# A change to a kernel

A Trainium2 kernel in raw Bass for eight cores. Each change is traced through the code before it is run; then its result is given, and at the end why.

## The inputs

From the reference program:

~~~python
kernel_name = 'mk_sandwich_d1_jaxref_1024_6cb6ac'
def setup_inputs(seed: int = 0):
    np.random.seed(seed)
    _w = jnp.asarray
    def _L0_attn_setup():
        import jax, jax.numpy as jnp
        import numpy as np
        EMB, HEADS, HIDDEN = (1024, 16, 64)
        BS, N = (2, 2048)
        key = jax.random.key(seed)
        ks = jax.random.split(key, 7)
        s_in = 1.0 / np.sqrt(EMB)
        s_u = 1.0 / np.sqrt(HEADS * HIDDEN)
        return {'x': jax.random.normal(ks[0], (BS, N, EMB), dtype=jnp.float32), 'w_q': jax.random.uniform(ks[1], (EMB, HEADS * HIDDEN), jnp.float32, -s_in, s_in), 'w_k': jax.random.uniform(ks[2], (EMB, HEADS * HIDDEN), jnp.float32, -s_in, s_in), 'w_v': jax.random.uniform(ks[3], (EMB, HEADS * HIDDEN), jnp.float32, -s_in, s_in), 'w_u': jax.random.uniform(ks[4], (HEADS * HIDDEN, EMB), jnp.float32, -s_u, s_u), 'b_u': jax.random.uniform(ks[5], (EMB,), jnp.float32, -s_u, s_u)}
    _L0_attn_in = _L0_attn_setup()
    def _L0_ffn_setup():
        import jax, jax.numpy as jnp
        import numpy as np
        from jax import lax
        T, B, I, M, O = (256, 64, 1024, 1024, 1024)
        def _xavier(key, shape):
            fan_out, fan_in = shape
            limit = float(np.sqrt(6.0 / (fan_in + fan_out)))
            return jax.random.uniform(key, shape, jnp.float32, -limit, limit)
        key = jax.random.key(seed)
        ks = jax.random.split(key, 9)
        x = jax.random.normal(ks[0], (T, B, I), jnp.float32)
        return {'x': x, 'wf': _xavier(ks[1], (M, I)), 'uf': _xavier(ks[2], (M, M)), 'bf': jnp.zeros((M,), jnp.float32), 'wi': _xavier(ks[3], (M, I)), 'ui': _xavier(ks[4], (M, M)), 'bi': jnp.zeros((M,), jnp.float32), 'wc': _xavier(ks[5], (M, I)), 'uc': _xavier(ks[6], (M, M)), 'bc': jnp.zeros((M,), jnp.float32), 'wo': _xavier(ks[7], (O, I)), 'uo': _xavier(ks[8], (O, M)), 'bo': jnp.zeros((O,), jnp.float32), 'in_c': jnp.zeros((M,), jnp.float32)}
    _L0_ffn_in = _L0_ffn_setup()
    _d = {
        "L0_attn_x": _L0_attn_in["x"],
        "L0_attn_w_q": _L0_attn_in["w_q"],
        "L0_attn_w_k": _L0_attn_in["w_k"],
        "L0_attn_w_v": _L0_attn_in["w_v"],
        "L0_attn_w_u": _L0_attn_in["w_u"],
        "L0_attn_b_u": _L0_attn_in["b_u"],
        "L0_ffn_wf": _L0_ffn_in["wf"],
        "L0_ffn_uf": _L0_ffn_in["uf"],
        "L0_ffn_bf": _L0_ffn_in["bf"],
        "L0_ffn_wi": _L0_ffn_in["wi"],
        "L0_ffn_ui": _L0_ffn_in["ui"],
        "L0_ffn_bi": _L0_ffn_in["bi"],
        "L0_ffn_wc": _L0_ffn_in["wc"],
        "L0_ffn_uc": _L0_ffn_in["uc"],
        "L0_ffn_bc": _L0_ffn_in["bc"],
        "L0_ffn_wo": _L0_ffn_in["wo"],
        "L0_ffn_uo": _L0_ffn_in["uo"],
        "L0_ffn_bo": _L0_ffn_in["bo"],
        "L0_ffn_in_c": _L0_ffn_in["in_c"],
    }
    _x0 = _d["L0_attn_x"]
    _d["L0_attn_x"] = jax.random.normal(jax.random.fold_in(jax.random.key(seed), 1), (16, 2048, 1024), dtype=_x0.dtype)
    del _x0
    return _d
~~~

## The kernel

This version passes the check below. Parts that the changes do not touch are left out, as marked.

~~~python
import math
import numpy as np
import ml_dtypes
import concourse.bass as bass
import concourse.mybir as mybir
from concourse.bass_utils import run_bass_kernel_spmd
F32 = mybir.dt.float32
BF16 = mybir.dt.bfloat16
I32 = mybir.dt.int32
AF = mybir.ActivationFunctionType
ALU = mybir.AluOpType
NCORES = 8
SEQ = 2048
D = 1024
NB = 16
NT = 16
# ... lines 17 to 20 left out
KVS = 64 * NB
LAG = 2
NZ = 16 * NB
NEX = 3
U0 = KVS - 16
UGAP = 10
UPRE = 3
END = U0 + UGAP * UPRE + 6
NU = 2 * NT
# ... lines 30 to 37 left out
FFN = ("wu", "wf", "wi", "wc", "uf", "ui", "uc", "uo", "wo")
def sub3(a, off, d1, d2):
    return bass.AP(a.tensor, a.offset + off, [[a.ap[0][0], a.ap[0][1]], d1, d2])
def sub4(a, off, d1, d2, d3):
    return bass.AP(a.tensor, a.offset + off, [[a.ap[0][0], a.ap[0][1]], d1, d2, d3])
def build_program():
# ... lines 44 to 55 left out
    bu_d = din("bu", [1, D])
# ... lines 57 to 59 left out
    bo_d = din("bo", [1, D])
# ... lines 61 to 63 left out
    ffnb = {n: dint(n + "_b", [128, 8192], BF16) for n in FFN}
# ... lines 65 to 68 left out
    def at(name, cols, dt, off=None, parts=128):
        size = cols * (2 if dt == BF16 else 4)
        if off is None:
            off = top[0]
            top[0] += (size + 31) // 32 * 32
        return nc.alloc_sbuf_tensor_at(name, [parts, cols], dt, offset=off, align_bytes=32).ap()
# ... lines 75 to 103 left out
    xs = [at(f"xs{i}", 1024, F32) for i in range(4)]
    o_lnb = here()
    lnb = [at(f"lnb{i}", 1024, BF16) for i in range(4)]
    identb = at("identb", 128, BF16)
    ones1 = at("ones1", 128, BF16)
# ... lines 109 to 114 stand in the diff
    sd = [at(f"sd{i}", 16, F32) for i in range(3)]
# ... lines 116 to 133 left out
    W = {"wu": at("wu_sb", 8192, BF16, o_b0),
# ... lines 135 to 155 left out
    bu_row = at("bu_row", 1024, BF16, o_pad)
    bo_row = at("bo_row", 1024, BF16, o_qx)
# ... lines 158 to 161 left out
    with ctx:
        E = ctx.enter_context
        def sem(name):
            return E(nc.semaphore(name))
        PA = E(nc.psum_tensor("PA", [128, 2048], F32)).ap()
        PB = E(nc.psum_tensor("PB", [128, 2048], F32)).ap()
        PT = [PA[:, 0:1024], PA[:, 1024:2048], PB[:, 0:1024], PB[:, 1024:2048]]
        SP2 = [PA[:, 0:512], PA[:, 512:1024]]
        T0 = [PB[:, 512 * i:512 * (i + 1)].bitcast(BF16) for i in range(2)]
        TO = PB[:, 1536:2048].bitcast(BF16)
        TL = [PA[:, 1024:1536].bitcast(BF16), PB[:, 1024:1536].bitcast(BF16)]
        KP = [PA[:, 1024:1536], PA[:, 1536:2048]]
        VP = [PB[:, 1024:1536], PB[:, 1536:2048]]
# ... lines 175 to 177 left out
        def done(u, g, j):
            return 14 * u + 7 * g + j + 1
        ALLP = 14 * 64
        def tform(gamma, f):
            return tf[:, 6144 * (gamma % 3) + 2048 * f:6144 * (gamma % 3) + 2048 * (f + 1)]
# ... lines 183 to 192 left out
        def vdest(u, g, half, par):
            return sub4(va[u % 2], 260 * (8 * g + par) + 130 * half, [520, 4], [65, 2], [1, 64])
        def v4(a):
            return sub4(a, 0, [128, 4], [64, 2], [1, 64])
        def k3(a):
            return sub3(a, 0, [128, 4], [1, 128])
        s_setup = sem("s_setup")
# ... lines 200 to 206 stand in the diff
        s_wq = sem("s_wq")
        s_cf = {n: sem("s_cf_" + n) for n in FFN}
# ... lines 209 to 219 left out
        s_st = sem("s_st")
        s_rs = sem("s_rs")
        s_ap = sem("s_ap")
        s_q = sem("s_q")
        s_qe = sem("s_qe")
        s_w = [sem(f"s_w{j}") for j in range(7)]
        s_k = sem("s_k")
        s_v = sem("s_v")
# ... lines 228 to 230 left out
        s_kc = {(h, p): sem(f"s_kc{h}{p}") for h in range(2) for p in range(2)}
        s_vs0 = sem("s_vs0")
        s_vs1 = sem("s_vs1")
        s_vt0 = sem("s_vt0")
# ... lines 235 to 240 stand in the diff
        s_msk = sem("s_msk")
# ... lines 242 to 244 left out
        s_wl = {n: sem("s_wl_" + n) for n in FFN}
# ... lines 246 to 259 left out
        s_l2e = sem("s_l2e")
# ... lines 261 to 281 left out
        def _(sp):
            def load_x(z):
                if z >= 3:
                    sp.wait_ge(s_ap if z < 19 else s_st, z - 2)
                b, j = divmod(z, 16)
                sp.dma_start(out=xs[z % 3], in_=xg[b, 128 * j:128 * (j + 1), :]
                             ).then_inc(s_x[z % 3], 16)
# ... lines 289 to 311 left out
            def store_rq(b):
                sp.wait_ge(s_rs, 4 * b + 4)
                if b >= 1:
                    sp.wait_ge(s_rq[(b - 1) % 2], 16 * ((b - 1) // 2 + 1))
                sp.dma_start(out=bass.AP(qrow.tensor, qrow.offset,
                                         [[qrow.ap[0][0], 1], [16, 16], [1, 16]]),
                             in_=r8[b % 3][0:16, :]).then_inc(s_qr, 16)
# ... lines 319 to 326 left out
            def store_w(u):
                if u == 0:
                    sp.wait_ge(s_ws0, 1)
                    sp.wait_ge(s_wcq[0], 16)
                    sp.dma_start(out=wscr[0], in_=wb).then_inc(s_wst, 16)
                else:
                    sp.wait_ge(s_ws, 4 * u)
                    sp.dma_start(out=wscr[u][:, 0:7168], in_=w2).then_inc(s_wst, 16)
            def load_w(u, j):
                sp.wait_ge(s_v, done(u - 1, 1, j))
                sp.wait_ge(s_wst, 16 * min(u + 1, 4))
                sp.dma_start(out=wb[:, 1024 * j:1024 * (j + 1)],
                             in_=wscr[u % 4][:, 1024 * j:1024 * (j + 1)]).then_inc(s_w[j], 16)
# ... lines 340 to 349 left out
            def load_ffn(name):
                sp.wait_ge(s_cf[name], 64)
                for h in range(2):
                    sp.dma_start(out=W[name][:, 4096 * h:4096 * (h + 1)],
                                 in_=ffnb[name][:, 4096 * h:4096 * (h + 1)]
                                 ).then_inc(s_wl[name], 16)
# ... lines 356 to 395 left out
            for z in range(3, 6):
                load_x(z)
            for G in range(END + 16):
# ... lines 399 to 416 stand in the diff
                if G == 13:
# ... lines 418 to 424 left out
                if G >= 20 and z < NZ:
                    if G % 4 == 0:
                        store_mean(z)
                    if G % 4 == 1:
                        if z + 3 < NZ:
# ... lines 430 to 440 stand in the diff
                        load_w(u, i - 10)
                if i == 0 and 1 <= u - 1 < 64:
                    load_w(u - 1, 6)
# ... lines 444 to 446 left out
                if G == 64 * 15 + 3:
                    sp.wait_ge(s_v, 14 * 60)
                    sp.wait_ge(s_q, 60)
                    load_ffn("wu")
                    load_ffn("wf")
                if A == U0 - 8:
                    sp.wait_ge(s_ap, NZ)
                    load_ofr(0)
                    load_ofr(1)
                if A == U0 + 1:
# ... lines 457 to 468 stand in the diff
                        u_stores(w - 1)
# ... lines 470 to 502 left out
            for i in range(8):
                sp.wait_ge(s_yst[i], 16 * (NU // 8))
        @blk.gpsimd
        def _(gp):
# ... lines 507 to 513 left out
            def chained():
# ... lines 515 to 530 stand in the diff
                gp.tensor_tensor(S3, A11, S3, ALU.subtract).then_inc(s_ws, 1)
                gp.wait_ge(s_ws, 4 * u - 2)
                gp.tensor_tensor(S4, A12, S2, ALU.subtract).then_inc(s_ws, 1)
            def pair_forms(b, p):
                e, o = EO[b % 2]
                g = p // 4
                gamma = 2 * b + g
                if b == 0:
                    gp.wait_ge(s_e0, 2 * p + 2)
                elif g == 1:
                    gp.wait_ge(s_v, done(4 * b - 1, 0, 6))
                elif b >= 2:
                    gp.wait_ge(s_v, done(4 * b - 5, 1, 6))
                else:
                    gp.wait_ge(s_wst, 64)
                b11 = sub3(e, 128 * p, [1024, 4], [1, 128])
                b21 = sub3(e, 4096 + 128 * p, [1024, 4], [1, 128])
                b12 = sub3(o, 128 * p, [1024, 4], [1, 128])
                b22 = sub3(o, 4096 + 128 * p, [1024, 4], [1, 128])
                t1, t2, t4 = (sub3(tform(gamma, f), 128 * (p % 4), [512, 4], [1, 128])
                              for f in range(3))
                chained()
                if b > 0:
                    gp.wait_ge(s_ap, 16 * b + 2 * p + 2)
                chain(gp.tensor_copy(sub3(qx[b % 2], 16 * p, [128, 4], [1, 16]),
                                     sub3(o, 128 * p, [1024, 4], [1, 16])))
                chain(gp.tensor_tensor(t1, b12, b11, ALU.subtract))
                chained()
                chain(gp.tensor_tensor(b12, b22, b12, ALU.subtract))
                chained()
                chain(gp.tensor_tensor(t2, b12, b11, ALU.add))
                chained()
                gp.tensor_tensor(t4, b21, t2, ALU.subtract).then_inc(s_tp, 1)
# ... lines 564 to 571 left out
            for i in range(NEX):
# ... lines 573 to 583 stand in the diff
                gp.wait_ge(s_xt[k], 16 * ((z - 16) // 3 + 1))
                gp.wait_ge(s_bc[z % 4], 16 * ((z - 16) // 4 + 1))
                if b >= 2:
                    gp.wait_ge(s_v, done(4 * b - 5, 1, 6))
                    gp.wait_ge(s_q, 4 * (b - 1))
                x3 = sub3(xt[k], 0, [128, 8], [1, 128])
                gp.tensor_tensor(sub3(EO[b % 2][j % 2], 128 * (j // 2), [1024, 8], [1, 128]), x3,
                                 sub3(bc[z % 4], 0, [0, 8], [1, 128]), ALU.subtract
                                 ).then_inc(s_ap, 1)
            def apply_l2(w):
# ... lines 594 to 596 left out
                gp.tensor_scalar(l2b[w % 2], x1t[w % 2], lrs[w % 2][:, 0:1],
                                 lnmr[w % 2][:, 0:1], ALU.mult, ALU.add).then_inc(s_l2a, 1)
            for z in range(10):
                apply_rows(z)
            for G in range(END + 16):
                A, i = G - 16, G % 16
                if G < 6:
                    apply_rows(10 + G)
                if G in (1, 3, 5, 7):
# ... lines 606 to 612 stand in the diff
                if G in (16, 25):
# ... lines 614 to 627 left out
                if 1 < b <= NB and q == 4:
                    pair_forms(b - 1, 7)
                k = 2 * ((G // 16 - 6) // 3) + (G // 16 - 6) % 3
                if i == 12 and 6 <= G // 16 < 60 and (G // 16 - 6) % 3 != 2 and k < 4 * len(FFN):
                    name, h = FFN[k // 4], k % 4
                    gp.dma_start(out=ffnb[name][:, 2048 * h:2048 * (h + 1)],
# ... lines 634 to 641 stand in the diff
                    if 1 <= w <= UPRE and r == 4:
                        apply_l2(w - 1)
            for t in range(NT):
                for m in range(8):
                    w = UPRE + 2 * t + (m >= 5)
                    if m in (2, 6) and w < NU:
# ... lines 648 to 656 left out
        def _(ve):
# ... lines 658 to 663 left out
            def ln_first(z):
                ve.wait_ge(s_x[z % 3], 16 * (z // 3 + 1))
                chain(ve.bn_stats(bnb[z % 4][:, 0:6], xs[z % 3][:, 0:512]))
            def ln_second(z):
                chain(ve.bn_stats(bnb[z % 4][:, 6:12], xs[z % 3][:, 512:1024]))
            def ln_mean(z):
# ... lines 670 to 678 stand in the diff
                chain(ve.tensor_tensor(S3, A11, S3, ALU.subtract))
                chained()
                ve.tensor_tensor(S4, A12, S2, ALU.subtract).then_inc(s_ws0, 1)
            def pair_forms(p):
                e, o = EO[0]
                ve.wait_ge(s_e0, 2 * p + 2)
                b11 = sub3(e, 128 * p, [1024, 4], [1, 128])
                b21 = sub3(e, 4096 + 128 * p, [1024, 4], [1, 128])
                b12 = sub3(o, 128 * p, [1024, 4], [1, 128])
                b22 = sub3(o, 4096 + 128 * p, [1024, 4], [1, 128])
                t1, t2, t4 = (sub3(tform(0, f), 128 * p, [512, 4], [1, 128]) for f in range(3))
                chain(ve.tensor_copy(sub3(qx[0], 16 * p, [128, 4], [1, 16]),
                                     sub3(o, 128 * p, [1024, 4], [1, 16])))
                chain(ve.tensor_tensor(t1, b12, b11, ALU.subtract))
                chained()
                chain(ve.tensor_tensor(b12, b22, b12, ALU.subtract))
                chained()
                chain(ve.tensor_tensor(t2, b12, b11, ALU.add))
                chained()
                ve.tensor_tensor(t4, b21, t2, ALU.subtract).then_inc(s_tp0, 1)
# ... lines 699 to 705 left out
            def evac_q(u):
                b = u // 4
                ve.wait_ge(s_q, u + 1)
                ve.wait_ge(s_rq[b % 2], 16 * (b // 2 + 1))
                if u == 0:
                    ve.wait_ge(s_setup, SETUP)
# ... lines 712 to 718 stand in the diff
            def full_stats(src, bn, dst):
# ... lines 720 to 802 left out
            def ln_all(z):
                ln_first(z)
                ln_second(z)
                ln_mean(z)
            def mask(A):
# ... lines 808 to 811 left out
                ve.tensor_tensor(diag, diag, sub3(mtab, 48 - zc, [64, 4], [1, 16 + zc]),
# ... lines 813 to 819 stand in the diff
                    ve.tensor_tensor(kdest(u, g, 0, 0), k3(yb), k3(ks), ALU.add
                                     ).then_inc(s_kc[0, 0], 1)
                if j == 4:
                    ve.wait_ge(s_kt0, gamma + 1)
                    ve.wait_ge(s_k, done(u, g, 4))
                    ve.tensor_tensor(kdest(u, g, 1, 1), k3(x), k3(ks), ALU.add
                                     ).then_inc(s_kc[1, 1], 1)
                if j == 5:
                    ve.wait_ge(s_ks1, gamma + 1)
                    ve.wait_ge(s_k, done(u, g, 5))
                    ve.tensor_tensor(kdest(u, g, 0, 1), k3(yb), k3(ks1), ALU.add
# ... lines 831 to 837 stand in the diff
                    ve.tensor_tensor(vdest(u, g, 0, 0), v4(yb), v4(vs), ALU.add
                                     ).then_inc(s_vc[0, 0], 1)
                if j == 4:
                    ve.wait_ge(s_vt0, gamma + 1)
                    ve.wait_ge(s_v, done(u, g, 4))
                    ve.tensor_tensor(vdest(u, g, 1, 1), v4(x), v4(vs), ALU.add
                                     ).then_inc(s_vc[1, 1], 1)
                if j == 5:
                    ve.wait_ge(s_vs1, gamma + 1)
# ... lines 847 to 858 stand in the diff
                if G == 16:
                    ve.wait_ge(s_small, 48)
                if 0 <= a < 64 and i == LAG + 8:
                    normalize(a, 0)
                if 1 <= a <= 64 and i == LAG:
# ... lines 864 to 866 left out
                if G < KVS:
# ... lines 868 to 871 left out
                    for g, j, kv in STEP_PRODUCTS[i]:
                        if kv == "k":
                            read_k(G // 16, g, j)
# ... lines 875 to 882 stand in the diff
                    if r == 0:
# ... lines 884 to 909 left out
            for t in range(NT):
                for m in range(8):
# ... lines 912 to 918 left out
                    t1, t2 = tt[2 * (n % 2):2 * (n % 2) + 2]
# ... lines 920 to 953 left out
        def _(sc):
# ... lines 955 to 974 left out
            def evac_t0(z):
                sc.wait_ge(s_t0, z + 1)
                sc.copy(sub3(EO[0][z % 2], 128 * (z // 2), [1024, 8], [1, 128]),
                        sub3(T0[z % 2], 0, [128, 8], [1, 128])).then_inc(s_e0, 1)
# ... lines 979 to 987 left out
            def evac_l2(w):
# ... lines 989 to 993 left out
                elif t < 2:
                    sc.wait_ge(s_av, U0)
# ... lines 996 to 1002 stand in the diff
                sc.wait_ge(s_act, nact[0])
# ... lines 1004 to 1019 left out
            def shift_x(w):
                p = w % 2
                sc.wait_ge(s_xm[p], 16 * (w // 2 + 1))
                sc.wait_ge(s_urs, w + 1)
# ... lines 1024 to 1030 stand in the diff
                if j == 2:
                    sc.wait_ge(s_k, done(u, g, 2))
                    sc.copy(ks1, x).then_inc(s_ks1, 1)
                if j == 3:
                    sc.wait_ge(s_k, done(u, g, 3))
                    sc.copy(ks, yb).then_inc(s_kt0, 1)
                if j == 6:
# ... lines 1038 to 1044 stand in the diff
                if j == 2:
                    sc.wait_ge(s_v, done(u, g, 2))
                    sc.copy(vs1, x).then_inc(s_vs1, 1)
# ... lines 1048 to 1065 stand in the diff
                if 0 <= A < KVS:
                    vs_ = 16 * i
# ... lines 1068 to 1077 left out
                                      AF.Exp, bias=lnr[A // 64 % 3][:, i:i + 1],
                                      scale=r8[A // 64 % 3][:, i:i + 1]).then_inc(s_exp, 1)
# ... lines 1080 to 1098 stand in the diff
                    if w < UPRE and r == 0:
                        evac_of(w)
                    if w < UPRE and r == 7:
                        u_rs(w)
                    if w < UPRE and r == 8:
# ... lines 1104 to 1110 stand in the diff
                for m in range(8):
                    n = 8 * t + m
# ... lines 1113 to 1119 stand in the diff
                    if m == 0 and w < NU:
                        evac_of(w)
                    if m == 4 and w + 1 < NU:
# ... lines 1123 to 1143 left out
        def _(te):
            def scores(A, pl):
# ... lines 1146 to 1160 left out
                mm = te.matmul(out, kf[a % 2][:, 2048 * pl + 128 * i:2048 * pl + 128 * (i + 1)],
# ... lines 1162 to 1165 left out
            def av(A):
                a, i = divmod(A, 16)
                vs = 16 * i
                te.wait_ge(s_msk, A + 1)
                if i == 0:
                    te.wait_ge(s_sd, 2 * (a // 4) + min(a % 4, 1) + 1)
                if i % 8 < 2:
                    for half in range(2):
                        te.wait_ge(s_vc[half, i % 2], 2 * a + i // 8 + 1)
                for blk in range(i // 8, 2):
                    if i == 0 and a > 0:
                        te.wait_ge(s_nrm, 2 * a - 1 + blk)
                    for hq in range(4):
                        q0 = 256 * hq + 128 * blk
                        mm = te.matmul(PB[:, 512 * blk + 65 * hq:512 * blk + 65 * (hq + 1)],
                                       ex[A % NEX][:, q0:q0 + 128],
                                       va[a % 2][:, 260 * i + 65 * hq:260 * i + 65 * (hq + 1)],
                                       start=(i == 0 and hq == 0), stop=(i == 7 + 8 * blk),
                                       skip_group_check=True)
                mm.then_inc(s_av, 1)
            def operands(u, g, j, kv):
                b, n = divmod(u, 4)
                if g == 0:
# ... lines 1189 to 1195 stand in the diff
                    if j == 0:
                        te.wait_ge(s_ap if b else s_e0, 16 * b + 8 * g + 8)
                    if j == 2 and b + g == 0:
                        te.wait_ge(s_tp0, 4)
                    elif j == 2:
# ... lines 1201 to 1213 stand in the diff
                    te.wait_ge(s_kc[0, 0], gamma + 1)
                if j == 4:
                    te.wait_ge(s_ks1, gamma + 1)
                if j == 5:
                    te.wait_ge(s_kt0, gamma + 1)
                if j == 6:
                    te.wait_ge(s_kc[1, 1], gamma + 1)
                operands(u, g, j, "k")
                for c in range(4):
                    mm = te.matmul(out, wb[:, 1024 * j + 128 * c:1024 * j + 128 * (c + 1)],
                                   form(u, g, j, c), start=(c == 0 and j in (0, 1, 3)),
                                   stop=True, skip_group_check=True)
# ... lines 1226 to 1236 stand in the diff
                    te.wait_ge(s_vc[0, 0], gamma + 1)
                if j == 4:
                    te.wait_ge(s_vs1, gamma + 1)
                if j == 5:
                    te.wait_ge(s_vt0, gamma + 1)
                if j == 6:
                    te.wait_ge(s_vc[1, 1], gamma + 1)
                operands(u, g, j, "v")
                for pp in range(4):
                    for c in range(4):
                        mm = te.matmul(out[:, 128 * pp:128 * (pp + 1)],
# ... lines 1248 to 1257 left out
            def q_quad(u):
                b = u // 4
                e, o = EO[b % 2]
                te.wait_ge(s_kc[0, 1], 2 * u + 2)
# ... lines 1262 to 1265 left out
                for pl in range(2):
                    for par in range(2):
                        for c in range(8):
                            if par == 0 or c >= 4:
                                x = sub3((e, o)[par], 1024 * c, [128, 8], [1, 16])
# ... lines 1271 to 1277 stand in the diff
                mm.then_inc(s_q, 1)
            def transpose_x(z):
                te.wait_ge(s_ap, z + 1)
                if z == 0:
                    te.wait_ge(s_setup, 2)
                if z >= 2:
                    te.wait_ge(s_e0, z - 1)
                for c in range(8):
                    mm = te.transpose(T0[z % 2][:, 128 * c:128 * (c + 1)],
                                      lnb[z % 4][:, 128 * c:128 * (c + 1)], identb)
                mm.then_inc(s_t0, 1)
            def transpose_of(w):
# ... lines 1290 to 1295 left out
                for c in range(8):
                    mm = te.transpose(TO[:, 128 * c:128 * (c + 1)],
                                      ofr[w % 2][:, 128 * c:128 * (c + 1)], identb)
# ... lines 1299 to 1312 stand in the diff
                t, st = divmod(w, 2)
                if dc0 == 0:
# ... lines 1315 to 1324 stand in the diff
                        te.matmul(PT[3][:, 512 * j:512 * (j + 1)],
                                  oft[t % 2][:, 256 * dc + 128 * st:256 * dc + 128 * (st + 1)],
                                  W["wu"][:, 1024 * dc + 512 * j:1024 * dc + 512 * (j + 1)],
                                  start=(dc == 0), stop=False, skip_group_check=True)
                if dc1 == 8:
                    for j in range(2):
                        mm = te.matmul(PT[3][:, 512 * j:512 * (j + 1)], ones1[0:1, :],
                                       bu_row[0:1, 512 * j:512 * (j + 1)],
                                       start=False, stop=True, skip_group_check=True)
                    mm.then_inc(s_u, 1)
            def gate_x(n):
                t, m = divmod(n, 8)
                P = PT[n % 3]
                if m == 0:
                    te.wait_ge(s_l2e, 2 * (t + 1))
                if n == 0:
                    for name in ("wf", "wi", "wc"):
# ... lines 1342 to 1348 stand in the diff
                    te.wait_ge(s_gact, n - 2)
                for gi, name in ((0, "wf"), (1, "wi"), (2, "wc")):
                    for ic in range(8):
                        te.matmul(P[:, 256 * gi:256 * (gi + 1)],
                                  W[name][:, 1024 * ic + 128 * m:1024 * ic + 128 * (m + 1)],
                                  l2[t % NL2][:, 256 * ic:256 * (ic + 1)],
                                  start=(ic == 0 and gi != 1), stop=False, skip_group_check=True)
            def gate_u(n):
                t, m = divmod(n, 8)
                P = PT[n % 3]
                if n == 0:
                    for name in ("uf", "ui", "uc"):
                        te.wait_ge(s_wl[name], 32)
# ... lines 1362 to 1364 left out
                for gi, name in ((0, "uf"), (1, "ui"), (2, "uc")):
                    for jc in range(8):
                        mm = te.matmul(P[:, 256 * gi:256 * (gi + 1)],
                                       W[name][:, 1024 * jc + 128 * m:1024 * jc + 128 * (m + 1)],
                                       cb[t % 2][:, 256 * jc:256 * (jc + 1)],
                                       start=False, stop=(jc == 7), skip_group_check=True)
# ... lines 1371 to 1377 stand in the diff
                u = G // 16
                todo = STEP_PRODUCTS[i] if G < KVS else ()
                if 0 <= A < KVS:
# ... lines 1381 to 1395 stand in the diff
                if A >= U0:
                    w, r = divmod(A - U0, UGAP)
                    if r == 0 and w < UPRE:
# ... lines 1399 to 1405 stand in the diff
                t, m = divmod(n, 8)
# ... lines 1407 to 1413 stand in the diff
                if m == 0 and w < NU:
                    transpose_of(w)
                if m == 4 and w + 1 < NU:
# ... lines 1417 to 1435 left out
            def add_cuo(f):
                st = f % 2
                te.wait_ge(s_cuoe, 2)
                for h in range(2):
                    mm = te.matmul(PT[f % 4][:, 512 * h:512 * (h + 1)], identb,
                                   cuo[st][:, 512 * h:512 * (h + 1)],
                                   start=False, stop=True, skip_group_check=True)
                mm.then_inc(s_wo, 1)
# ... lines 1444 to 1449 stand in the diff
                for mc in range(8):
# ... lines 1451 to 1455 left out
                for h in range(2):
                    mm = te.matmul(PT[2 + st][:, 512 * h:512 * (h + 1)], ones1[0:1, :],
# ... lines 1458 to 1527 left out
~~~

## The check

Each version is built for the chip and then run in the instruction-level simulator with its race detector on. The run must end, and the outputs must be finite and agree with the reference within bounds. A version can fail by a data race, a semaphore race, a deadlock, NaN or inf, wrong values, a read of memory that it has not written, or a refusal by the build. The simulator fills memory that was never written with NaN and refuses most reads of bytes that still belong to an earlier tile.

## Change 1, to the kernel above

~~~diff
--- before.py
+++ after.py
@@ -109,6 +109,7 @@
     mtab = at("mtab", 256, BF16)
     bnb = [at(f"bnb{i}", 12, F32) for i in range(4)]
     mv = [at(f"mv{i}", 32, F32) for i in range(3)]
+    nm = at("nm", 16, F32)
     lv = [at(f"lv{i}", 4, F32) for i in range(2)]
     r8 = [at(f"r8_{i}", 16, F32) for i in range(3)]
     lnr = [at(f"lnr{i}", 16, F32) for i in range(3)]
@@ -200,7 +201,7 @@
         s_small = sem("s_small")
         s_brow = sem("s_brow")
         s_wst = sem("s_wst")
-        s_wc = sem("s_wc")
+        s_wc = [sem(f"s_wc{u}") for u in range(4)]
         s_wcq = [sem(f"s_wcq{u}") for u in range(4)]
         s_ws0 = sem("s_ws0")
         s_ws = sem("s_ws")
@@ -235,6 +236,7 @@
         s_vc = {(h, p): sem(f"s_vc{h}{p}") for h in range(2) for p in range(2)}
         s_pl = sem("s_pl")
         s_tp0 = sem("s_tp0")
+        s_nm = sem("s_nm")
         s_tp = sem("s_tp")
         s_s = sem("s_s")
         s_exp = sem("s_exp")
@@ -399,18 +401,22 @@
                 A, i = G - 16, G % 16
                 a = A // 16
                 u = G // 16 + 1
-                if G < 17:
+                if G < 9 or 14 <= G < 17:
                     load_x(6 + G)
+                if G == 12:
+                    load_x(19)
+                if G == 9:
+                    for z in range(15, 19):
+                        load_x(z)
                 if G == 10:
                     load_xt(16)
                 if 11 <= G < 15:
                     store_mean(5 + G)
                 if 12 <= G < 16:
                     load_mean(4 + G)
-                if G % 64 == 1 and G < KVS:
-                    if G > 1:
-                        store_rq(G // 64)
-                if G % 64 == 2 and G > 2 and G < KVS:
+                if G % 64 == 6 and 6 < G < KVS:
+                    store_rq(G // 64)
+                if G % 64 == 8 and 8 < G < KVS:
                     load_rq(G // 64)
                 if G == 12:
                     store_rq(0)
@@ -430,11 +436,14 @@
                             load_x(z + 3)
                         load_xt(z)
                         load_mean(z)
-                if G == 2:
+                if G == 13:
                     store_w(0)
-                if G in (9, 18, 27):
-                    store_w(G // 9)
-                if u < 64:
+                if G in (13, 18, 27):
+                    store_w((13, 18, 27).index(G) + 1)
+                if G == 13:
+                    for j in range(4):
+                        load_w(1, j)
+                if u < 64 and G not in (9, 11, 12, 13):
                     if i == 9:
                         load_w(u, 0)
                     if i >= 11:
@@ -457,12 +466,6 @@
                     sp.wait_ge(s_ap, NZ)
                     load_xm(0)
                     load_xm(1)
-                    sp.wait_ge(s_v, ALLP)
-                    load_ffn("wi")
-                    load_ffn("wc")
-                    load_ffn("uf")
-                    load_ffn("ui")
-                    load_ffn("uc")
                 if A >= U0:
                     w, r = divmod(A - U0, UGAP)
                     if r == 5 and 1 <= w <= UPRE:
@@ -515,16 +518,16 @@
                 gp.wait_ge(s_pl, npl[0])
             def cast_w(u):
                 dst = wb if u == 0 else w2
-                if u > 0:
+                if u > 1:
                     gp.wait_ge(s_wst, 16 * u)
                 for d0, d1, c0 in ((0, 2048, 0), (4096, 5120, 2048), (6144, 7168, 3072)):
                     gp.dma_start(out=dst[:, d0:d1], in_=wkv_d[u][:, c0:c0 + d1 - d0]
-                                 ).then_inc(s_wc, 16)
+                                 ).then_inc(s_wc[u], 16)
                 gp.dma_start(out=wb[:, 7168:9216] if u == 0 else wscr[u][:, 7168:9216],
                              in_=wq_d[u]).then_inc(s_wcq[u], 16)
             def weight_forms(u):
                 A11, A12, S2, S1, S3, S4, A22 = (w2[:, 1024 * j:1024 * (j + 1)] for j in range(7))
-                gp.wait_ge(s_wc, 48 * (u + 1))
+                gp.wait_ge(s_wc[u], 48)
                 gp.tensor_tensor(S1, S3, A22, ALU.add).then_inc(s_ws, 1)
                 gp.wait_ge(s_ws, 4 * u - 3)
                 gp.tensor_tensor(S2, S1, A11, ALU.subtract).then_inc(s_ws, 1)
@@ -573,11 +576,11 @@
                 ms = gp.memset(ex[i], 0.0)
             ms.then_inc(s_setup, 1)
             def apply_rows(z):
-                gp.wait_ge(s_st, z + 1)
+                gp.wait_ge(s_nm, z + 1)
                 if z >= 4:
                     gp.wait_ge(s_t0, z - 3)
-                gp.tensor_scalar(lnb[z % 4], xs[z % 3], mv[0][:, 2 * z:2 * z + 1], 1.0,
-                                 ALU.subtract, ALU.mult).then_inc(s_ap, 1)
+                gp.tensor_scalar(lnb[z % 4], xs[z % 3], 1.0, nm[:, z:z + 1],
+                                 ALU.mult, ALU.add).then_inc(s_ap, 1)
             def apply_ln(z):
                 b, j = divmod(z, 16)
                 k = (z - 16) % 3
@@ -606,7 +609,7 @@
                     pair_forms(0, 4 + G // 2)
                 if G == 1:
                     cast_w(1)
-                if G == 6:
+                if G == 8:
                     weight_forms(1)
                 if G in (11, 19):
                     cast_w(2 + G // 19)
@@ -634,8 +637,16 @@
                                  in_=ffn_d[name][:, 2048 * h:2048 * (h + 1)]
                                  ).then_inc(s_cf[name], 16)
                 if A == U0 + 1:
-                    gp.wait_ge(s_q, 64)
+                    gp.wait_ge(s_v, ALLP)
+                    for name in ("wi", "wc", "uf", "ui", "uc"):
+                        gp.wait_ge(s_cf[name], 64)
+                        for h in range(2):
+                            gp.dma_start(out=W[name][:, 4096 * h:4096 * (h + 1)],
+                                         in_=ffnb[name][:, 4096 * h:4096 * (h + 1)]
+                                         ).then_inc(s_wl[name], 16)
+                if A == U0 - 2:
                     gp.dma_start(out=bu_row[0:1, :], in_=bu_d).then_inc(s_brow, 16)
+                if A == U0 + 2:
                     gp.dma_start(out=bo_row[0:1, :], in_=bo_d).then_inc(s_brow, 16)
                 if A >= U0:
                     w, r = divmod(A - U0, UGAP)
@@ -670,9 +681,13 @@
                 b, j = divmod(z, 16)
                 chained()
                 ve.bn_aggr(mv[b % 3][:, 2 * j:2 * j + 2], bnb[z % 4]).then_inc(s_st, 1)
+                if z < 16:
+                    ve.wait_ge(s_st, z + 1)
+                    ve.tensor_scalar(nm[:, z:z + 1], mv[0][:, 2 * z:2 * z + 1], -1.0, None,
+                                     ALU.mult).then_inc(s_nm, 1)
             def weight_forms():
                 A11, A12, S2, S1, S3, S4, A22 = (wb[:, 1024 * j:1024 * (j + 1)] for j in range(7))
-                ve.wait_ge(s_wc, 48)
+                ve.wait_ge(s_wc[0], 48)
                 chain(ve.tensor_tensor(S1, S3, A22, ALU.add))
                 chained()
                 chain(ve.tensor_tensor(S2, S1, A11, ALU.subtract))
@@ -712,7 +727,7 @@
                 for h in range(2):
                     r = slice(64 * h, 64 * (h + 1))
                     mm = ve.tensor_tensor(sub4(qb[u % 2][r, :], 512 * h, [256, 2], [16, 16], [1, 16]),
-                                          sub4(KP[u % 2][r, :], 0, [256, 2], [16, 16], [1, 16]),
+                                          sub4(KP[0][r, :], 0, [256, 2], [16, 16], [1, 16]),
                                           sub4(rq[b % 2][r, :], 0, [0, 2], [1, 16], [16, 16]),
                                           ALU.mult)
                 mm.then_inc(s_qe, 1)
@@ -813,7 +828,7 @@
                                  ALU.min).then_inc(s_msk, 1)
             def read_k(u, g, j):
                 gamma = 2 * u + g
-                x, yb = KP[(u + g) % 2], KP[(u + g + 1) % 2]
+                x, yb = KP[g], KP[1 - g]
                 if j == 1:
                     ve.wait_ge(s_ks0, gamma + 1)
                     ve.wait_ge(s_k, done(u, g, 1))
@@ -831,7 +846,7 @@
                                      ).then_inc(s_kc[0, 1], 1)
             def read_v(u, g, j):
                 gamma = 2 * u + g
-                x, yb = VP[(u + g) % 2], VP[(u + g + 1) % 2]
+                x, yb = VP[g], VP[1 - g]
                 if j == 1:
                     ve.wait_ge(s_vs0, gamma + 1)
                     ve.wait_ge(s_v, done(u, g, 1))
@@ -847,12 +862,15 @@
                     ve.wait_ge(s_v, done(u, g, 5))
                     ve.tensor_tensor(vdest(u, g, 0, 1), v4(yb), v4(vs1), ALU.add
                                      ).then_inc(s_vc[0, 1], 1)
-            for z in range(12):
+                if j == 6:
+                    ve.wait_ge(s_v, done(u, g, 6))
+                    ve.tensor_copy(vdest(u, g, 1, 0), v4(x)).then_inc(s_vc[1, 0], 1)
+            for z in range(13):
                 ln_all(z)
-                if z == 6:
+                if z == 4:
                     weight_forms()
-                if z >= 5 and z % 2 == 1:
-                    pair_forms((z - 5) // 2)
+                if 3 <= z < 10 and z % 2 == 1:
+                    pair_forms((z - 3) // 2)
             for G in range(END + 16):
                 A, i = G - 16, G % 16
                 a = A // 16
@@ -875,8 +893,8 @@
                         else:
                             read_v(G // 16, g, j)
                 z, r = 16 + G // 4, G % 4
-                if G < 4:
-                    ln_all(12 + G)
+                if G < 3:
+                    ln_all(13 + G)
                 elif 10 <= G < 14:
                     ln_all(6 + G)
                 elif 20 <= z < NZ:
@@ -996,7 +1014,7 @@
                 else:
                     sc.wait_ge(s_s, n_scores(KVS - 1, 1))
                 sc.copy(sub3(l2[t % NL2], 128 * st, [256, 8], [1, 128]),
-                        sub3(TL[w >= UPRE], 0, [128, 8], [1, 128])).then_inc(s_l2e, 1)
+                        sub3(TL[w >= UPRE - 1], 0, [128, 8], [1, 128])).then_inc(s_l2e, 1)
             def small_chain(inst):
                 nact[0] += 1
                 inst.then_inc(s_act, 1)
@@ -1024,7 +1042,7 @@
                 sc.activation(xmt[p], xmt[p], AF.Identity,
                               bias=unm[p][:, 0:1]).then_inc(s_xsh, 1)
             def snap_k(u, g, j):
-                x, yb = KP[(u + g) % 2], KP[(u + g + 1) % 2]
+                x, yb = KP[g], KP[1 - g]
                 if j == 0:
                     sc.wait_ge(s_k, done(u, g, 0))
                     sc.copy(ks, x).then_inc(s_ks0, 1)
@@ -1038,7 +1056,7 @@
                     sc.wait_ge(s_k, done(u, g, 6))
                     sc.copy(kdest(u, g, 1, 0), k3(x)).then_inc(s_kc[1, 0], 1)
             def snap_v(u, g, j):
-                x, yb = VP[(u + g) % 2], VP[(u + g + 1) % 2]
+                x, yb = VP[g], VP[1 - g]
                 if j == 0:
                     sc.wait_ge(s_v, done(u, g, 0))
                     sc.copy(vs, x).then_inc(s_vs0, 1)
@@ -1048,18 +1066,14 @@
                 if j == 3:
                     sc.wait_ge(s_v, done(u, g, 3))
                     sc.copy(vs, yb).then_inc(s_vt0, 1)
-                if j == 6:
-                    sc.wait_ge(s_v, done(u, g, 6))
-                    sc.copy(vdest(u, g, 1, 0), v4(x)).then_inc(s_vc[1, 0], 1)
             def snap(u, g, j, kv):
                 if kv == "k":
                     snap_k(u, g, j)
                 else:
                     snap_v(u, g, j)
             sc.wait_ge(s_setup, 1)
-            for z in range(12):
-                if z >= 2:
-                    evac_t0(z - 2)
+            for z in range(8):
+                evac_t0(z)
             for G in range(END + 16):
                 A, i = G - 16, G % 16
                 a = A // 16
@@ -1080,19 +1094,19 @@
                 if G < KVS:
                     g, j, kv = STEP_PRODUCTS[i][0]
                     snap(G // 16, g, j, kv)
+                    if G < 8:
+                        evac_t0(8 + G)
                 if 0 <= A < KVS and i < 8:
                     exp_pair(A, 1)
                 if G < KVS and COUNTS[i] == 2:
                     g, j, kv = STEP_PRODUCTS[i][1]
                     snap(G // 16, g, j, kv)
-                if G < 6:
-                    evac_t0(10 + G)
                 if 8 <= G < 12:
                     group_stats(G - 8)
                 if G == 15:
                     group_stats(4)
-                k = (G + 49) // 16
-                if G >= 31 and i == 15 and k < NZ // 4:
+                k = G // 16 + 3
+                if G >= 36 and i == 4 and k < NZ // 4:
                     group_stats(k)
                 if A >= U0:
                     w, r = divmod(A - U0, UGAP)
@@ -1104,7 +1118,7 @@
                         shift_x(w)
                     if 1 <= w <= UPRE and r == 3:
                         l2_rs(w - 1)
-                    if 1 <= w <= UPRE and r == 5:
+                    if 1 <= w < UPRE and r == 5:
                         evac_l2(w - 1)
             sc.wait_ge(s_small, 48)
             for t in range(NT):
@@ -1113,7 +1127,7 @@
                     w = UPRE + 2 * t + (m >= 5)
                     f, i, g = gates[n % 2]
                     P = PT[n % 3]
-                    if m == 0 and t > 0 and w - 1 < NU:
+                    if m == 0 and w - 1 < NU:
                         evac_l2(w - 1)
                     if m == 4 and w < NU:
                         evac_l2(w)
@@ -1189,7 +1203,7 @@
                     if u > 0:
                         te.wait_ge(s_w[j], 16 * u)
                     elif j == 0:
-                        te.wait_ge(s_wc, 48)
+                        te.wait_ge(s_wc[0], 48)
                     elif j == 2:
                         te.wait_ge(s_ws0, 1)
                 if n == 0 and kv == "k":
@@ -1201,13 +1215,13 @@
                         te.wait_ge(s_tp, 8 * b + 4 * g)
             def k_prod(u, g, j):
                 gamma = 2 * u + g
-                out = KP[(u + g + (j in (1, 3, 5))) % 2]
-                if j == 0 and gamma > 0:
-                    te.wait_ge(s_kc[0, 1] if g else s_kc[1, 0], gamma)
-                if j == 1 and g == 1:
+                out = KP[(g + (j in (1, 3, 5))) % 2]
+                if j == 0 and g == 1:
+                    te.wait_ge(s_kc[0, 1], gamma)
+                if j == 0 and g == 0 and u > 0:
+                    te.wait_ge(s_qe, u)
+                if j == 1 and gamma > 0:
                     te.wait_ge(s_kc[1, 0], gamma)
-                if j == 1 and g == 0 and u > 0:
-                    te.wait_ge(s_qe, u)
                 if j == 2:
                     te.wait_ge(s_ks0, gamma + 1)
                 if j == 3:
@@ -1226,11 +1240,11 @@
                 mm.then_inc(s_k, 1)
             def v_prod(u, g, j):
                 gamma = 2 * u + g
-                out = VP[(u + g + (j in (1, 3, 5))) % 2]
+                out = VP[(g + (j in (1, 3, 5))) % 2]
                 if j == 0 and gamma > 0:
-                    te.wait_ge(s_vc[0, 1] if g else s_vc[1, 0], gamma)
+                    te.wait_ge(s_vc[0, 1], gamma)
                 if j == 1 and gamma > 0:
-                    te.wait_ge(s_vc[1, 0] if g else s_vc[0, 1], gamma)
+                    te.wait_ge(s_vc[1, 0], gamma)
                 if j == 2:
                     te.wait_ge(s_vs0, gamma + 1)
                 if j == 3:
@@ -1271,7 +1285,7 @@
                             else:
                                 x = qx[b % 2][:, 128 * c:128 * (c + 1)]
                             col = 7168 + 256 * c + 128 * pl
-                            mm = te.matmul(sub3(KP[u % 2], 256 * pl + 16 * par, [32, 8], [1, 16]),
+                            mm = te.matmul(sub3(KP[0], 256 * pl + 16 * par, [32, 8], [1, 16]),
                                            wb[:, col:col + 128], x,
                                            start=(pl == 0 and par == 0 and c == 0),
                                            stop=True, skip_group_check=True)
@@ -1299,14 +1313,14 @@
                 mm.then_inc(s_tof, 1)
             def transpose_l2(w):
                 te.wait_ge(s_l2a, w + 1)
-                if w < UPRE:
+                if w < UPRE - 1:
                     for c in s_kc.values():
                         te.wait_ge(c, 128)
                     te.wait_ge(s_qe, 64)
                     if w > 0:
                         te.wait_ge(s_l2e, w)
                 for c in range(8):
-                    mm = te.transpose(TL[w >= UPRE][:, 128 * c:128 * (c + 1)],
+                    mm = te.transpose(TL[w >= UPRE - 1][:, 128 * c:128 * (c + 1)],
                                       l2b[w % 2][:, 128 * c:128 * (c + 1)], identb)
                 mm.then_inc(s_t2, 1)
             def u_part(w, dc0, dc1):
@@ -1315,10 +1329,10 @@
                     te.wait_ge(s_oe, w + 1)
                     if w == 0:
                         te.wait_ge(s_wl["wu"], 32)
-                        te.wait_ge(s_brow, 32)
+                        te.wait_ge(s_brow, 16)
                     else:
                         te.wait_ge(s_x1, w)
-                    if w > UPRE:
+                    if w >= UPRE:
                         te.wait_ge(s_l2e, w)
                 for dc in range(dc0, dc1):
                     for j in range(2):
@@ -1342,7 +1356,7 @@
                         te.wait_ge(s_wl[name], 32)
                     te.wait_ge(s_exp, n_scores(KVS - 1, 1))
                 if n == 1:
-                    te.wait_ge(s_l2e, UPRE)
+                    te.wait_ge(s_l2e, UPRE - 1)
                 if n == 2:
                     te.wait_ge(s_nrm, 128)
                 if n >= 3:
@@ -1371,7 +1385,7 @@
                     if gi == 1:
                         mm.then_inc(s_gfi, 1)
                 mm.then_inc(s_gg, 1)
-            for z in range(10):
+            for z in range(8):
                 transpose_x(z)
             for G in range(END + 16):
                 A, i = G - 16, G % 16
@@ -1381,15 +1395,17 @@
                     scores(A, 0)
                     if i >= 8:
                         scores(A, 1)
+                if LAG <= A < KVS + LAG and i == 15:
+                    av(A - LAG)
                 if G < KVS and i == 15:
                     q_quad(u)
                 for g, j, kv in todo[0:1]:
                     product(u, g, j, kv)
-                if G < 6:
-                    transpose_x(10 + G)
+                if G < 8:
+                    transpose_x(8 + G)
                 if 0 <= A < KVS and i < 8:
                     scores(A, 1)
-                if LAG <= A < KVS + LAG:
+                if LAG <= A < KVS + LAG and i != 15:
                     av(A - LAG)
                 for g, j, kv in todo[1:2]:
                     product(u, g, j, kv)
@@ -1399,7 +1415,7 @@
                         transpose_of(w)
                     if 1 <= r < 5 and w < UPRE:
                         u_part(w, 2 * r - 2, 2 * r)
-                    if r == 5 and 1 <= w <= UPRE:
+                    if r == 5 and 1 <= w < UPRE:
                         transpose_l2(w - 1)
             gate_x(0)
             for n in range(NF):
@@ -1407,7 +1423,7 @@
                 w = UPRE + 2 * t + (m >= 5)
                 if n + 1 < NF:
                     gate_x(n + 1)
-                if m == 0 and t > 0 and w - 1 < NU:
+                if m == 0 and w - 1 < NU:
                     transpose_l2(w - 1)
                 if m == 4 and w < NU:
                     transpose_l2(w)
@@ -1444,6 +1460,7 @@
             wo_tile(0)
             wo_tile(1)
             te.wait_ge(s_wl["uo"], 32)
+            te.wait_ge(s_brow, 32)
             te.wait_ge(s_cb, 8 * NT)
             te.wait_ge(s_x1, NU)
             for st in range(2):
~~~

### Trace

1. Hunks in order.
 - Adds `nm` (64 bytes per partition); `s_wc` becomes four semaphores; adds `s_nm`.
 - SP: `load_x(15..18)` at G=9, `load_x(19)` at G=12; `store_rq`/`load_rq` at G%64 = 6 and 8; `store_w(0)`, `store_w(1)` and `load_w(1, 0..3)` at G=13; five FFN loads removed.
 - GpSimd: `cast_w(1)` loses its `s_wst` wait; `apply_rows` adds `nm`; `weight_forms(1)` at G=8; gains the FFN loads at A=U0+1; `bu_row` DMA at U0-2, `bo_row` DMA at U0+2, both on `s_brow`; the `s_q` wait goes.
 - VectorE: computes `nm`; prologue of 13 tiles; KP/VP chosen by g alone; takes v j=6.
 - ScalarE: prologue of 8 evacuations, 8 more at G<8; `group_stats` at i=4; `evac_l2(2)` moved to the tail.
 - TensorE: matching bank waits, `av` before `q_quad` at i=15, `s_brow` wait of 16 at `u_part(0)` and 32 before the output tail, `TL` switches at w=2.

2. Is `nm` written before it is read? `bn_aggr` increments `s_st`; VectorE waits `s_st` at z+1, writes column z, increments `s_nm`; GpSimd waits `s_nm` at z+1. z=0 and z=15 both hold. The result x*1.0 + (-mean) is the old value. Scalar operands of 1.0 and a [P,1] are legal.

3. Does the prologue stall? TensorE transposes 0..7, ScalarE evacuates 0..7, GpSimd applies 0..9. `apply_rows(9)` needs `s_t0` 6. VectorE's `pair_forms(3)` at z=9 needs `s_e0` 8, which `evac_t0(7)` gives. At G=1, `pair_forms(0, 4)` needs `s_e0` 10: `transpose_x(9)` and `evac_t0(9)` are both at G=1, and the tile was applied in the GpSimd prologue. At G=7, p=7 needs 16: tile 15 at G=7, applied at G=5. The g=1 products' step depends on `STEP_PRODUCTS`, which is left out; the `load_w` schedule (j=0 at i=9) puts them around step 8.

4. Loads of x: 6..14 at G=0..8, 15..18 at G=9, 19 at G=12, 20..22 at G=14..16; none is missing. `load_x(18)` waits `s_ap` 16, given at GpSimd G=5. `load_x(19)` waits `s_st` 17, from `ln_all(16)` at VectorE G=10, whose data is loaded at SP G=9.

5. Can SP at G=13 be in a cycle? It needs `s_ws0`, `s_ws` 4 (GpSimd G=8) and `s_v` up to 11. GpSimd at G=11 waits `s_wst` 32 for `cast_w(2)`, and both stores are issued before the `load_w` waits. VectorE through G=13 needs only tile 19, already loaded. `load_w` waits 32, so the store of `wb` has finished reading before the overwrite. `store_w(2)` needs `s_ws` 8, which follows `cast_w(2)`, so no later increment can fill that 32. No cycle on the printed lines.

6. `cast_w(1)` without its wait: the wait once ordered the increments of the shared `s_wc`. With `s_wc[u]`, each semaphore has exactly three DMAs and a wait for 48. The address of `w2` is left out.

7. K banks. For g=0, x=KP[0] and yb=KP[1]; g=1 swaps. g=1 j=0 writes KP[1], last read at j=5: `s_kc[0, 1]` at gamma closes it. j=1 writes KP[0], last read at j=6: `s_kc[1, 0]`. `q_quad` writes KP[0], g=1's yb, behind `s_kc[0, 1]` 2u+2. The next u's j=0 waits `s_qe` u, and j=1 waits `s_kc[1, 0]` 2u. For u=63 the same counts are 126 and 128. `evac_q` reads KP[0], as written.

8. V banks: j=0 waits `s_vc[0, 1]`, j=1 waits `s_vc[1, 0]`, each at gamma. `s_vc[1, 0]` now has one incrementer, VectorE, which calls `read_v` for every v product. Its copy keeps the source and destination shapes of the neighbouring adds. For g=0 it fills va blocks 0..7, while the late `av` at G=16u and 16u+1 reads blocks 14 and 15.

9. `group_stats`: k=5 at G=36, k=7 at G=68, k=63 at G=964. `store_rq(1)` at G=70 waits `s_rs` 8 and `store_rq(15)` is at G=966, each behind its group. Tile 31 has its statistics by G=63. The writers of `s_sd` are left out.

10. Tail. `transpose_l2(2)` uses PB bank 2, which PT[3] shares. `s_l2a` 3 follows the x1 read of `u_part(2)`; `u_part(3)` waits `s_l2e` 3 under `w >= UPRE`. `gate_x(0)` needs `s_l2e` 2 and `gate_x(1)` needs 2, both given by `evac_l2(0)` and `evac_l2(1)`. `gate_x(8)` needs 4, given during t=0.

11. FFN loads on GpSimd wait `s_v` ALLP, so products and their operands are finished. `bo_row` in the qx space follows the same wait, and `q_quad(63)` precedes the last v products in TensorE's order.

12. `s_brow`. At A=U0-2, `gp.dma_start(out=bu_row[0:1, :], in_=bu_d).then_inc(s_brow, 16)`; at A=U0+2 the same for `bo_row`. Between them GpSimd waits on `s_v` and `s_cf` only; nothing waits for `bu_row` to land. TensorE reaches `te.wait_ge(s_brow, 16)` in `u_part(0, ...)` at A=U0+1. Does any line hold the second DMA behind this wait? `s_v` ALLP is reached at G=KVS-1, before `u_part(0)`, so it does not. `apply_l2(0)` would depend on `u_part(0)`, but it comes at w=1, r=4, after U0+2.

13. So both DMAs can be in flight while TensorE waits for 16. The Trainium skill's DMA page says that a semaphore counts engines finishing independently, and that with two DMAs in flight on one semaphore a wait can pass early on the later one's increments. The same page denies FIFO completion on a queue. For example, 10 increments of `bu_row` and 6 of `bo_row` meet the wait. The earlier wait of 32 covered both whole transfers and was sound. The four-step gap and the FFN loads between make early arrival likely in time, but they are not an order. The later wait of 32 is a full count and is sound.

14. Weighing: banks, ring slots and starting order close. The one open fault is the 16 on `s_brow`, which increments of two unordered DMAs can meet. A race detector should report it even when timing gives right values. The hidden addresses of `w2` and `o_pad` remain lesser doubts. The forecast is a semaphore race at `u_part(0)`.

Verdict before the run: it fails with a semaphore race (chance of passing: 24 in 100).

### Result

The version failed with a semaphore race.

~~~text
SemaphoreRace: Pool (I-7625) increments semaphore 102:s_brow from 16 to 32 and is not ordered after PE (I-60370)'s wait for it >= 16, which can be met by Pool (I-7608) (incremented it to 16) and also by this update: on hardware the wait may pass after either.
~~~

## Trying a fix

Step 13 found this: I-7625 is the `bo_row` DMA (16 to 32), I-7608 the `bu_row` DMA, I-60370 the wait for 16 in `u_part(0)`. The later DMA must follow that wait; `s_u` 1, raised by `u_part(0)`'s last matmul, supplies this without another semaphore.

~~~diff
--- before.py
+++ after.py
@@ -648,4 +648,5 @@
                     gp.dma_start(out=bu_row[0:1, :], in_=bu_d).then_inc(s_brow, 16)
                 if A == U0 + 2:
+                    gp.wait_ge(s_u, 1)
                     gp.dma_start(out=bo_row[0:1, :], in_=bo_d).then_inc(s_brow, 16)
                 if A >= U0:
~~~

TensorE passes its wait for 16 before the matmul that raises `s_u`, so the second increment now follows it. The final wait of 32 stays full. The new risk is a cycle: GpSimd stops at U0+2 until TensorE ends U0+4. Its next printed work, `apply_l2(0)`, comes at U0+14 and is not needed before then. The hidden place of `o_pad`, now written at U0-2, could still hold a second fault. Chance of passing: 80 in 100.

The patched version passed the check.

The run confirms that `s_u` 1 sets the `bo_row` load behind TensorE's wait without a deadlock, and that `o_pad` hid no reported fault; the patched version was not run on a chip. The patch cures the fault. It gives up issuing the `bo_row` load beside `u_part(0)`, since `s_u` rises only with that part's last matmul; a semaphore of its own for `bo_row` would need no such order. The try's "The later DMA must follow that wait" is too strict: the DMA would also be safe if GpSimd itself first waited for `bu_row`'s 16 on `s_brow`.

## Why change 1 failed

The deciding rule is in the Trainium skill's DMA page: with two DMAs in flight on one semaphore, engine completions of the later can fill the earlier one's count. A chip could therefore read `bu_row` before it has landed (not run). The kernel before the change issued the two loads together but waited for 32, which only both full transfers can reach.

The trace in hindsight. The forecast before the change's run was right. Steps 12 and 13 decided it: two increments of 16, a wait for 16, and no order between the second DMA and the wait.

Step 8 is false in "For g=0 it fills va blocks 0..7": `vdest(u, g, 1, 0)` steps by 520, two blocks of 260, so the copy writes its half of blocks 0, 2, 4 and 6. Its conclusion stands, since blocks 14 and 15 are still not touched.

Step 3 leans on the unprinted `STEP_PRODUCTS`. The addresses of `w2` and `o_pad`, step 14's lesser doubts, are the same in the patched version, and its pass shows no fault there in the simulator.

To carry over. When a change turns one wait for the sum of two DMAs into a wait for the first one's share, check that the second DMA is issued only after that wait or after the first DMA's full count has arrived, or that each DMA in flight has its own semaphore.
